# A change to a kernel

A Trainium2 kernel in raw Bass for eight cores. Each change is traced through the code before it is run; then its result is given, and at the end why.

## The inputs

From the reference program:

~~~python
kernel_name = 'mk_recurrent_d1_jaxref_1024_e7d087'
def setup_inputs(seed: int = 0):
    np.random.seed(seed)
    _w = jnp.asarray
    def _L0_attn_setup():
        import jax, jax.numpy as jnp
        import numpy as np
        B, T, V = (4, 4096, 1024)
        NB = 64
        C = 256
        key = jax.random.key(seed)
        ks = jax.random.split(key, 8)
        return {'x': jax.random.normal(ks[0], (B, T, V), dtype=jnp.float32), 'basis': jax.random.normal(ks[1], (V, 2 * NB), dtype=jnp.float32), 'q_coeffs': jax.random.normal(ks[2], (C, 2 * NB), dtype=jnp.float32) * 0.02, 'k_coeffs': jax.random.normal(ks[3], (C, 2 * NB), dtype=jnp.float32) * 0.02, 'v_coeffs': jax.random.normal(ks[4], (C, 2 * NB), dtype=jnp.float32) * 0.02, 'o_coeffs': jax.random.normal(ks[5], (C, 2 * NB), dtype=jnp.float32) * 0.02, 'decay_logit': jnp.float32(3.0), 'out_scale': jnp.float32(0.1)}
    _L0_attn_in = _L0_attn_setup()
    def _L0_ffn_setup():
        import jax, jax.numpy as jnp
        import numpy as np
        B, S, D_MODEL, D_HIDDEN = (4, 2048, 1024, 4096)
        def act_quant(x):
            scale = 127.0 / jnp.clip(jnp.max(jnp.abs(x), axis=-1, keepdims=True), 1e-05)
            return jnp.clip(jnp.round(x * scale), -128, 127) / scale
        def weight_quant(w):
            scale = 1.0 / jnp.clip(jnp.mean(jnp.abs(w)), 1e-05)
            return jnp.clip(jnp.round(w * scale), -1, 1) / scale
        def bit_linear(x, w):
            xq = x + jax.lax.stop_gradient(act_quant(x) - x)
            wq = w + jax.lax.stop_gradient(weight_quant(w) - w)
            return jnp.einsum('bsd,hd->bsh', xq, wq)
        def depthwise_conv1d(x_bcl, w, b):
            y = jax.lax.conv_general_dilated(x_bcl, w, window_strides=(1,), padding=[(1, 1)], dimension_numbers=('NCH', 'OIH', 'NCH'), feature_group_count=x_bcl.shape[1])
            return y + b[None, :, None]
        key = jax.random.key(seed)
        ks = jax.random.split(key, 5)
        lim1 = 1.0 / np.sqrt(D_MODEL)
        lim2 = 1.0 / np.sqrt(D_HIDDEN)
        limc = 1.0 / np.sqrt(3.0)
        return {'x': jax.random.normal(ks[0], (B, S, D_MODEL), dtype=jnp.float32), 'w1': jax.random.uniform(ks[1], (D_HIDDEN, D_MODEL), jnp.float32, -lim1, lim1), 'conv_w': jax.random.uniform(ks[2], (D_HIDDEN, 1, 3), jnp.float32, -limc, limc), 'conv_b': jax.random.uniform(ks[3], (D_HIDDEN,), jnp.float32, -limc, limc), 'w2': jax.random.uniform(ks[4], (D_MODEL, D_HIDDEN), jnp.float32, -lim2, lim2)}
    _L0_ffn_in = _L0_ffn_setup()
    _d = {
        "L0_attn_x": _L0_attn_in["x"],
        "L0_attn_basis": _L0_attn_in["basis"],
        "L0_attn_q_coeffs": _L0_attn_in["q_coeffs"],
        "L0_attn_k_coeffs": _L0_attn_in["k_coeffs"],
        "L0_attn_v_coeffs": _L0_attn_in["v_coeffs"],
        "L0_attn_o_coeffs": _L0_attn_in["o_coeffs"],
        "L0_attn_decay_logit": _L0_attn_in["decay_logit"],
        "L0_attn_out_scale": _L0_attn_in["out_scale"],
        "L0_ffn_w1": _L0_ffn_in["w1"],
        "L0_ffn_conv_w": _L0_ffn_in["conv_w"],
        "L0_ffn_conv_b": _L0_ffn_in["conv_b"],
        "L0_ffn_w2": _L0_ffn_in["w2"],
    }
    _x0 = _d["L0_attn_x"]
    _d["L0_attn_x"] = jax.random.normal(jax.random.fold_in(jax.random.key(seed), 1), (16, 2048, 1024), dtype=_x0.dtype)
    del _x0
    return _d
~~~

## The kernel

This version passes the check below. Parts that the changes do not touch are left out, as marked.

~~~python
import numpy as np
import concourse.bass as bass
import concourse.mybir as mybir
from concourse.bass_utils import run_bass_kernel_spmd
from contextlib import ExitStack
F32 = mybir.dt.float32
BF16 = mybir.dt.bfloat16
F16 = mybir.dt.float16
F8 = mybir.dt.float8e4
I32 = mybir.dt.int32
AF = mybir.ActivationFunctionType
ALU = mybir.AluOpType
AX = mybir.AxisListType
# ... lines 14 to 17 left out
ROWS = NB_BATCH * S_FULL
D = 1024
H = 4096
C = 256
NB = 128
GT = 256
HC = H // 128
DCK = D // 128
HSW = GT + 2
GPB = S_FULL // GT
NG = ROWS // GT
# ... lines 29 to 31 left out
MAGIC = 12582912.0
SEED = float(0x5f3759df)
W1M, SW1, W2M, SW2, LND, DCN, OSC, DVC, DLG, SIG, SE, MSUM = range(12)
VAR, RST, NWT, NMR, MX1, MD1, R1, SCL, MX2, MD2, R2 = range(12, 34, 2)
SCG = 34
# ... lines 37 to 42 left out
def host_consts():
    i = np.arange(128)
    eye = np.eye(128, dtype=np.float32)
    return dict(
        emat=np.maximum(i[:, None] - i[None, :] - 1, 0).astype(np.float32),
        mmat=(i[:, None] > i[None, :]).astype(np.float32),
        eyef=eye,
        onem=np.ones((128, 128), np.float32),
# ... lines 51 to 53 left out
def build_nc():
# ... lines 55 to 57 left out
    for name, shape in [
            ("x", [ROWS, D]), ("basis", [D, NB]), ("basisT", [NB, D]),
            ("qc", [C, NB]), ("kc", [C, NB]), ("vc", [C, NB]),
            ("oc", [C, NB]), ("w1r", [NP, 128, 2048]),
            ("w2r", [NP, 128, 2048]), ("convw", [128, HC * 3]),
            ("convb", [128, HC]), ("dlogit", [1]),
            ("oscale", [1])] + [(k, list(v.shape))
# ... lines 65 to 72 stand in the diff
        return nc.alloc_sbuf_tensor_at("sb_" + name, shape, dtype, offset=offset)
    def sbuf(name, shape, dtype):
        nonlocal top
        size = {F32: 4, I32: 4, BF16: 2, F16: 2, F8: 1}[dtype]
        for s in shape[1:]:
            size *= s
        t = at(name, shape, dtype, top)
        top += (size + 31) // 32 * 32
        return t
    w1q = sbuf("w1q", [128, HC, DCK, 128], F8)
    zone = top
    ring = [sbuf("h%d" % i, [128, HC, HSW], F16) for i in range(3)]
    slot_at = [zone + 16512 * (s // 2) + 8192 * (s % 2) for s in range(6)]
    diag_at = top
    diag = sbuf("diag", [128, HC * 3, 128], F16)
# ... lines 88 to 95 left out
    raw = [at("raw%d" % s, [128, 2048], F32, slot_at[s]) for s in range(14)]
# ... lines 97 to 99 left out
    xqb = sbuf("xqb", [128, 2, D], BF16)
    xqT_at = top
    xqT = [sbuf("xqT%d" % i, [128, DCK, GT], BF16) for i in range(2)]
    basis_f = at("basis_f", [128, DCK, NB], F32, xqT_at)
    basisT_f = at("basisT_f", [128, D], F32, xqT_at + 4096)
    xnT_at = top
    xnT = sbuf("xnT", [128, DCK, GT], BF16)
    coef_f = at("coef_f", [128, 4, 2, NB], F32, xnT_at)
    basis = sbuf("basis", [128, DCK, NB], BF16)
    basisT = sbuf("basisT", [128, D], BF16)
    eyef = sbuf("eyef", [128, 128], F32)
# ... lines 111 to 117 stand in the diff
    mqk = sbuf("mqk", [128, 128], BF16)
    convw = sbuf("convw", [128, HC * 3], F32)
    convb = sbuf("convb", [128, HC], F32)
    cols = sbuf("cols", [128, 40], F32)
    sums = sbuf("sums", [128, 2, 16], F32)
    bst = sbuf("bst", [128, 2, 2, 6], F32)
    mv = sbuf("mv", [128, 2, 2], F32)
    scolb = [sbuf("scolb%d" % i, [128, GT], F32) for i in range(2)]
# ... lines 126 to 132 stand in the diff
    vw = sbuf("vw", [128, 2, 128], BF16)
    xbd = sbuf("xbd", [128, 2, 128], BF16)
# ... lines 135 to 155 stand in the diff
    def col(i, n=1):
        return cols[:, i:i + n]
    def bf(bank):
        return bank[:, 0:512].bitcast(BF16)
    def slot_loads(s, upto):
        order = (PASS1_SLOT + [2, 3] + W2A_SLOT + W2B_SLOT)[:upto]
        return order.count(s)
    N_RE, N_W2A, N_W2B = 16, 18, 34
# ... lines 164 to 168 left out
    def sync_program(y):
        for dst, src in [
                (xin[:, :, :], din["x"][row0(0):row0(0) + GT, :].rearrange(
                    "(a p) d -> p a d", p=128))]:
            y.dma_start(out=dst, in_=src).then_inc(S["xl"], 16)
# ... lines 174 to 186 left out
        for dst, src in consts:
            y.dma_start(out=dst, in_=src,
                        allow_slow_non_contiguous=True).then_inc(S["const"], 16)
# ... lines 190 to 201 left out
        for p in range(-1, NG + 3):
            for m in range(16):
# ... lines 204 to 210 left out
                if 4 <= t < 20:
                    j = t - 4
                    if j < 2:
                        y.wait_ge(S["w1q"], j + 5)
                    else:
                        y.wait_ge(S["ws2"], j - 1)
# ... lines 217 to 219 left out
                if 20 <= t < 36:
                    j = t - 20
                    s = W2B_SLOT[j]
                    if j == 0:
                        y.wait_ge(S["w1q"], 14)
                    elif j < 3:
                        y.wait_ge(S["ws2"], 14 + j)
# ... lines 227 to 229 left out
                    y.dma_start(out=raw[s][:, :], in_=din["w2r"][j]).then_inc(
                        S["raw%d" % s], 16)
                if m in (1, 9) and 0 <= p - 3:
                    i, tl = p - 3, m // 8
                    y.wait_ge(S["fin"], 2 * i + tl + 1)
                    r = row0(i) + tl * 128
                    y.dma_start(out=out_ap[r:r + 128, :],
                                in_=g[:, :]).then_inc(S["st"], 16)
                    if 2 * i + tl + 1 < 2 * NG:
                        load_res(y, 2 * i + tl + 1)
# ... lines 240 to 267 stand in the diff
    def load_x(y, e):
        y.wait_ge(S["xn"], 4 * e)
        y.dma_start(out=xin[:, :, :],
                    in_=din["x"][row0(e):row0(e) + GT, :].rearrange(
                        "(a p) d -> p a d", p=128)).then_inc(S["xl"], 16)
    def load_res(y, k):
        r = row0(k // 2) + (k % 2) * 128
        y.dma_start(out=xres[:, :],
                    in_=din["x"][r:r + 128, :]).then_inc(S["xr"], 16)
    def tensor_program(t):
        t.wait_ge(S["const"], 16 * 16)
        for a, b, o in ((0, 1, 0), (2, 3, 128)):
            for cc in range(2):
                mm = t.matmul(out=psG[:, o:o + 128], lhsT=coef_f[:, a, cc, :],
                              rhs=coef_f[:, b, cc, :], start=(cc == 0),
                              stop=(cc == 1))
        mm.then_inc(S["pcst"], 1)
        t.wait_ge(S["cst"], 1)
        def turn(src, tl, bank, n):
            o = bf(bank)
            for dk in range(DCK):
                mm = t.transpose(out=o[:, dk * 128:(dk + 1) * 128],
                                 in_=src[:, tl, dk * 128:(dk + 1) * 128],
                                 identity=eye_b[:, :])
            mm.then_inc(S["pT"], 1)
        def f1(p, m):
            k = 16 * p + m
            if m == 0:
                t.wait_ge(S["te"], 4 * p + 4)
            if p == 0:
                t.wait_ge(S["w1q"], m + 1)
            if k >= 2:
                t.wait_ge(S["hev"], k - 1)
            for cc in range(2):
                for dk in range(DCK):
                    mm = t.matmul(out=psAB[m % 2][:, cc * 256:(cc + 1) * 256],
                                  lhsT=w1q[:, 2 * m + cc, dk, :],
                                  rhs=xqT[p % 2][:, dk, :],
                                  start=(dk == 0), stop=(dk == DCK - 1))
            mm.then_inc(S["pf1"], 1)
        def cv(i, n):
            if n == 0:
                t.wait_ge(S["rh"], i + 1)
                if i == 2:
                    t.wait_ge(S["re2"], 1)
# ... lines 313 to 319 stand in the diff
                for kk in range(3):
                    mm = t.matmul(out=psCD[n % 2][:, cc * 256:(cc + 1) * 256],
                                  lhsT=diag[:, (2 * n + cc) * 3 + kk, :],
                                  rhs=ring[i % 3][:, 2 * n + cc, kk:kk + GT],
                                  start=(kk == 0), stop=(kk == 2))
            mm.then_inc(S["pcv"], 1)
        def f2(i, k):
            tl, q = k // 8, k % 8
            if tl == 0:
                t.wait_ge(S["hq"], 8 * i + q + 1)
            if q == 0:
                t.wait_ge(S["gate"], 2 * (2 * i + tl))
            for c in range(4 * q, 4 * q + 4):
                for o, bank in ((0, psE), (512, psF)):
                    mm = t.matmul(out=bank[:, 0:512],
                                  lhsT=ring[i % 3][:, c, 1 + tl * 128:
                                                   129 + tl * 128],
                                  rhs=w2q[:, c, o:o + 512],
                                  start=(c == 0), stop=(c == HC - 1))
            mm.then_inc(S["pf2"], 1)
        def sx(i, tl):
            banks = (psH, psG) if tl else (psG, psH)
            t.wait_ge(S["sx"], 2 * (2 * i + tl))
# ... lines 343 to 354 stand in the diff
            e = p + 1
            has_e = 0 <= e < NG
            done = 4 * (p - 3)
            if m in (0, 8) and 0 <= p - 3 < NG:
                sx(p - 3, m // 8)
            if has_e and m == 1:
                t.wait_ge(S["xn"], 4 * e + 2)
# ... lines 362 to 368 stand in the diff
            if has_e and m == 2:
                t.wait_ge(S["xn"], 4 * e + 4)
                if p >= 3:
                    t.wait_ge(S["sx"], done + 2)
# ... lines 373 to 378 stand in the diff
                                  stop=(dk == DCK - 1))
                mm.then_inc(S["pXB"], 1)
            if m == 4 and p == 1:
                t.wait_ge(S["ws2"], 16)
                t.wait_ge(S["te"], 4 * e + 2)
                t.matmul(out=psH[:, 0:16], lhsT=onem[:, :], rhs=sums[:, 1, :],
                         start=True, stop=True).then_inc(S["pm"], 1)
            if m == 4 and 0 <= p - 2 < NG:
                i = p - 2
                t.wait_ge(S["amd"], i + 1)
                if has_e:
                    t.wait_ge(S["te"], 4 * e + 2)
                elif p >= 3:
                    t.wait_ge(S["sx"], done + 2)
                o = psH[:, 0:512].bitcast(F16)
                for tl in range(2):
                    mm = t.transpose(out=o[:, tl * 128:(tl + 1) * 128],
                                     in_=am[:, tl * 128:(tl + 1) * 128],
                                     identity=eye_h[:, :])
# ... lines 398 to 433 stand in the diff
                if not fresh:
                    t.matmul(out=bank[:, 0:128], lhsT=sbf[:, :],
                             rhs=qfT[:, tl * 128:(tl + 1) * 128],
                             start=False, stop=True)
# ... lines 438 to 460 stand in the diff
                if 0 <= p < NG:
                    f1(p, m)
                u = k - 16 - LC
                if 0 <= u < 16 * NG:
                    cv(u // 16, u % 16)
                misc(p, m)
                u = k - 32 - LF
                if 0 <= u < 16 * NG:
                    f2(u // 16, u % 16)
    def vector_program(v):
        n_vs = 0
        def chain(inst):
            nonlocal n_vs
            n_vs += 1
            inst.then_inc(S["vs"], 1)
            v.wait_ge(S["vs"], n_vs)
        def ts(out, in0, s1, s2, op0, op1=None, **kw):
            if op1 is None:
                return v.tensor_scalar(out=out, in0=in0, scalar1=s1, scalar2=s2,
                                       op0=op0, **kw)
            return v.tensor_scalar(out=out, in0=in0, scalar1=s1, scalar2=s2,
                                   op0=op0, op1=op1, **kw)
        v.wait_ge(S["const"], 16 * 16)
# ... lines 484 to 490 left out
        v.tensor_copy(out=wi[:, 0:128], in_=psG[:, 128:256]).then_inc(S["cst"], 1)
        v.wait_ge(S["amsk"], 1)
        v.tensor_tensor(out=dtmask[:, :], in0=dtmask[:, :], in1=mmat[:, :],
                        op=ALU.mult).then_inc(S["cst"], 1)
        v.wait_ge(S["cst"], 2)
        def stats(e, tl):
            v.wait_ge(S["xl"], 16 * (e + 1))
            if tl == 0 and e:
                v.wait_ge(S["nwt"], e)
            for k in range(2):
                inst = v.bn_stats(out=bst[:, tl, k, :],
                                  in_=xin[:, tl, k * 512:(k + 1) * 512])
            chain(inst)
            inst = v.bn_aggr(out=mv[:, tl, :], in_=bst[:, tl, :, :])
# ... lines 505 to 510 left out
            ts(col(RST, 2).bitcast(I32), col(RST, 2).bitcast(I32), -1.0, SEED,
               ALU.mult, ALU.add).then_inc(S["bn"], 1)
        def absmax_x(e, tl):
            v.wait_ge(S["xn"], 4 * e + (1 if tl else 3))
            inst = v.reduce_max(out=col(MX1 + tl), in_=xn32[:, tl, :], axis=AX.X,
                                apply_absolute_value=True)
            if tl == 0:
                chain(inst)
# ... lines 519 to 527 stand in the diff
            chain(ts(xn32[:, tl, :], xn32[:, tl, :], col(R1 + tl), MAGIC,
                     ALU.mult, ALU.add))
            ts(xqb[:, tl, :], xn32[:, tl, :], MAGIC, None,
               ALU.subtract).then_inc(S["xq"], 1)
        def sum_w1(j):
            s = PASS1_SLOT[j]
            v.wait_ge(S["raw%d" % s], 16 * slot_loads(s, j + 1))
            v.reduce_sum(out=sums[:, 0, j:j + 1], in_=raw[s][:, :], axis=AX.X,
                         apply_absolute_value=True).then_inc(S["sum1"], 1)
        def mean_w(w, bank, k):
            v.wait_ge(S["pm"], k)
            chain(v.reduce_sum(out=col(MSUM), in_=bank[:, 0:16], axis=AX.X))
            mslot, sslot = (W2M, SW2) if w else (W1M, SW1)
            chain(ts(col(mslot), col(MSUM), 1.0 / float(D * H), 1e-5,
                     ALU.mult, ALU.max))
            inst = v.reciprocal(out=col(sslot), in_=col(mslot))
            inst.then_inc(S["w2m" if w else "w1m"], 1)
            v.wait_ge(S["w2m" if w else "w1m"], 1)
        def quant_w(w, j):
            if w == 0:
                s = j if j < 14 else j - 12
                dst = w1q[:, 2 * j:2 * j + 2, :, :].rearrange("p a b c -> p (a b c)")
# ... lines 550 to 563 stand in the diff
                v.wait_ge(S["w2q"], 16 if m else 11)
            v.wait_ge(S["pf1"], 16 * p + m + 1)
            v.tensor_tensor(
                out=ring[p % 3][:, 2 * m:2 * m + 2, 1:GT + 1],
                in0=psAB[m % 2][:, 0:512].rearrange("p (a q) -> p a q", a=2),
# ... lines 569 to 608 stand in the diff
                    out=qs[:, :, :], in0=hv,
                    in1=rb.ap().unsqueeze(1).broadcast_to([128, 4, GT]),
                    op=ALU.mult).then_inc(S["qm"], 1)
            else:
                v.wait_ge(S["qm"], 8 * i + k + 1)
                ts(hv, qs[:, :, :], MAGIC, MAGIC, ALU.add,
                   ALU.subtract).then_inc(S["hq"], 1)
        def attention_q(e):
            v.wait_ge(S["v1e"], 3 * e + 3)
            v.tensor_tensor(
                out=qfT[:, :].rearrange("p (a q) -> p a q", a=2),
                in0=psG[:, 0:256].rearrange("p (a q) -> p a q", a=2),
                in1=qrow.ap().unsqueeze(1).broadcast_to([128, 2, 128]),
                op=ALU.mult).then_inc(S["qf"], 1)
        def attention_mask(e):
# ... lines 624 to 635 stand in the diff
            if first(e) and tl == 1:
                inst = v.tensor_copy(out=s32[:, :], in_=bank[:, 128:256])
            else:
                inst = v.scalar_tensor_tensor(
                    out=s32[:, :], in0=s32[:, :], scalar=col(DCN),
                    in1=bank[:, 128:256], op0=ALU.mult, op1=ALU.add)
            inst.then_inc(S["su"], 1)
        def final(i, tl, hh):
            k = 2 * i + tl
            bank = (psG, psH)[hh ^ tl]
            gs = g[:, hh * 512:(hh + 1) * 512]
            v.wait_ge(S["gate"], 2 * k + hh + 1)
            v.wait_ge(S["ps"], 2 * k + hh + 1)
            v.tensor_tensor(out=gs, in0=gs, in1=bank[:, 0:512],
                            op=ALU.mult).then_inc(S["sx"], 1)
        def add_res(i, tl):
            k = 2 * i + tl
            v.wait_ge(S["xr"], 16 * (k + 1))
            v.wait_ge(S["sx"], 2 * k + 2)
            v.tensor_tensor(out=g[:, :], in0=g[:, :], in1=xres[:, :],
                            op=ALU.add).then_inc(S["fin"], 1)
        for p in phases:
            e = p + 1
            has_e = 0 <= e < NG
            has_a = 0 <= p + 2 < NG
            for m in range(16):
# ... lines 662 to 697 left out
                if has_e:
                    if m == 1:
                        absmax_x(e, 1)
                    if m == 2:
                        absmax_x(e, 0)
                        if p >= 0:
                            scale_col(e)
# ... lines 705 to 717 stand in the diff
                    scale_col(0)
    def scalar_program(s):
        def copy(out, in_, **kw):
            return s.activation(out=out, in_=in_, func=AF.Identity, **kw)
        s.wait_ge(S["const"], 16 * 16)
        s.activation(out=col(SIG), in_=col(DLG), func=AF.Sigmoid).then_inc(
            S["acol"], 1)
        s.wait_ge(S["acol"], 1)
        s.activation(out=col(LND), in_=col(SIG), func=AF.Ln).then_inc(S["acol"], 1)
        s.wait_ge(S["acol"], 2)
# ... lines 728 to 730 left out
        s.activation(out=dtmask[:, :], in_=dtmask[:, :], func=AF.Exp,
                     scale=col(LND)).then_inc(S["amsk"], 1)
        s.wait_ge(S["amsk"], 1)
        def norm(e, tl, b16):
            if tl == 1 and not b16:
                s.wait_ge(S["nwt"], e + 1)
                s.wait_ge(S["xl"], 16 * (e + 1))
                if e:
                    s.wait_ge(S["xq"], 2 * e)
                    s.wait_ge(S["pT"], 4 * (e - 1) + 2)
            dst = xnb if b16 else xn32
            copy(dst[:, tl, :], xin[:, tl, :], bias=col(NMR + tl),
                 scale=col(RST + tl)).then_inc(S["xn"], 1)
        def scale_w(w, j):
            if w == 0:
                sl = j if j < 14 else j - 12
                if j >= 14:
                    s.wait_ge(S["raw%d" % sl], 16 * slot_loads(sl, N_RE + j - 13))
                else:
                    s.wait_ge(S["raw%d" % sl], 16 * slot_loads(sl, N_RE))
                s.wait_ge(S["w1m"], 1)
            else:
                sl = W2B_SLOT[j]
                s.wait_ge(S["raw%d" % sl], 16 * slot_loads(sl, N_W2B + j + 1))
                s.wait_ge(S["w2m"], 1)
            copy(raw[sl][:, :], raw[sl][:, :],
                 scale=col(SW2 if w else SW1)).then_inc(
                     S["w2s" if w else "w1s"], 1)
        def sum_w2(j):
            sl = W2A_SLOT[j]
            s.wait_ge(S["raw%d" % sl], 16 * slot_loads(sl, N_W2A + j + 1))
            s.activation(out=raw[sl][:, :], in_=raw[sl][:, :], func=AF.Abs,
                         accum_out=sums[:, 1, j:j + 1]).then_inc(S["ws2"], 1)
        def silu(i, n):
            if n == 0:
                s.wait_ge(S["rh"], min(i + 2, NG))
            s.wait_ge(S["pcv"], 16 * i + n + 1)
            for cc in range(2):
                inst = s.activation(
                    out=ring[i % 3][:, 2 * n + cc, 1:GT + 1],
# ... lines 771 to 780 stand in the diff
                s.activation(out=g[:, hh * 512:(hh + 1) * 512],
                             in_=bank[:, 0:512], func=AF.Silu,
                             scale=col(SCG + 2 * (i % 2) + tl)).then_inc(
                                 S["gate"], 1)
        def turned(e, k):
            tl = 1 - k % 2
# ... lines 787 to 839 stand in the diff
        n_g = 0
        def newton(e):
            gp.wait_ge(S["bn"], e + 1)
            if e:
                gp.wait_ge(S["xn"], 4 * e)
            for _ in range(3):
                step(gp.tensor_tensor(out=col(NWT, 2), in0=col(RST, 2),
                                      in1=col(RST, 2), op=ALU.mult))
# ... lines 848 to 856 left out
            gp.tensor_scalar(out=col(NMR, 2), in0=col(NMR, 2), scalar1=-1.0,
                             scalar2=None, op0=ALU.mult).then_inc(S["nwt"], 1)
        def step(inst):
            nonlocal n_g
            n_g += 1
            inst.then_inc(S["ng"], 1)
            gp.wait_ge(S["ng"], n_g)
        def right_edge(i):
            if first(i):
                if i:
                    gp.wait_ge(S["hev"], 16 * i)
                gp.memset(ring[i % 3][:, :, GT + 1], 0.0).then_inc(S["rh"], 1)
            else:
                gp.wait_ge(S["hev"], 16 * i)
                gp.tensor_copy(out=edge[:, :] if i == 2 else
                               ring[i % 3][:, :, GT + 1],
                               in_=ring[(i - 1) % 3][:, :, 1]).then_inc(S["rh"], 1)
        def left_edge(i, b):
            cs = slice(4 * b, 4 * b + 4)
            if last(i):
                gp.memset(ring[i % 3][:, cs, 0], 0.0).then_inc(S["lh"], 1)
            else:
                gp.wait_ge(S["hev"], 16 * (i + 1) + 2 * b + 2)
                gp.tensor_copy(out=ring[i % 3][:, cs, 0],
                               in_=ring[(i + 1) % 3][:, cs, GT]).then_inc(S["lh"], 1)
        gp.wait_ge(S["cst"], 2)
        for p in phases:
            for m in range(16):
                if m == 0 and 0 <= p < NG and p != 0:
                    right_edge(p)
# ... lines 887 to 899 stand in the diff
                    newton(p + 2)
                if p == 2 and m == 8:
                    gp.wait_ge(S["w2q"], 16)
                    gp.wait_ge(S["rh"], 3)
                    gp.tensor_copy(out=ring[2][:, :, GT + 1],
# ... lines 905 to 913 left out
def kernel(L0_attn_x, L0_attn_basis, L0_attn_q_coeffs, L0_attn_k_coeffs,
# ... lines 915 to 923 left out
    com = dict(
# ... lines 925 to 930 left out
        convw=f32(f32(L0_ffn_conv_w).reshape(HC, 128, 3).transpose(
# ... lines 932 to 946 left out
    return np.concatenate(outs, axis=0)
~~~

## The check

Each version is built for the chip and then run in the instruction-level simulator with its race detector on. The run must end, and the outputs must be finite and agree with the reference within bounds. A version can fail by a data race, a semaphore race, a deadlock, NaN or inf, wrong values, a read of memory that it has not written, or a refusal by the build. The simulator fills memory that was never written with NaN and refuses most reads of bytes that still belong to an earlier tile.

## Change 1, to the kernel above

~~~diff
--- before.py
+++ after.py
@@ -65,8 +65,6 @@
                                 for k, v in host_consts().items()]:
         din[name] = nc.dram_tensor(name, shape, F32, kind="ExternalInput").ap()
     out_ap = nc.dram_tensor("out", [ROWS, D], F32, kind="ExternalOutput").ap()
-    scolD = nc.dram_tensor("scolD", [2, GT], F32, kind="Internal").ap()
-    rD = nc.dram_tensor("rD", [2, GT], F32, kind="Internal").ap()
     ctx = ExitStack()
     top = (nc.sbuf_base + 31) // 32 * 32
     def at(name, shape, dtype, offset):
@@ -111,7 +109,6 @@
     eye_b = sbuf("eye_b", [128, 128], BF16)
     eye_h = sbuf("eye_h", [128, 128], F16)
     onem = sbuf("onem", [128, 128], F32)
-    mmat = sbuf("mmat", [128, 128], F32)
     dtmask = sbuf("dtmask", [128, 128], F32)
     qrow = sbuf("qrow", [128, 128], F32)
     wi = sbuf("wi", [128, 256], BF16)
@@ -126,7 +123,11 @@
     rb = sbuf("rb", [128, GT], F32)
     edge = sbuf("edge", [128, HC], F16)
     am = sbuf("am", [128, GT], F16)
-    amt = sbuf("amt", [128, GT], F16)
+    absb = sbuf("absb", [128, 4, GT], F16)
+    acc_at = top
+    acc = sbuf("acc", [128, 4, GT], F16)
+    mmat = at("mmat", [128, 128], F32, acc_at)
+    dg = sbuf("dg", [128, 2, 128], F32)
     xbT = sbuf("xbT", [128, GT], BF16)
     qmT = sbuf("qmT", [128, GT], BF16)
     qfT = sbuf("qfT", [128, GT], BF16)
@@ -135,21 +136,22 @@
     at_sb = sbuf("at", [128, 2, 128], BF16)
     s32 = sbuf("s32", [128, 128], F32)
     sbf = sbuf("sbf", [128, 128], BF16)
-    uT = [sbuf("uT%d" % i, [128, 2, 128], BF16) for i in range(5)]
+    uT = [sbuf("uT%d" % i, [128, 2, 128], BF16) for i in range(4)]
     assert top <= nc.sbuf_usable_end, top
+    print("top",top,nc.sbuf_usable_end)
     ps = {k: ctx.enter_context(nc.psum_tensor("ps" + k, [128, 512], F32))
           for k in "ABCDEFGH"}
     psAB = [ps["A"], ps["B"]]
     psCD = [ps["C"], ps["D"]]
     psE, psF, psG, psH = ps["E"], ps["F"], ps["G"], ps["H"]
-    names = ["const", "xl", "xr", "st", "scw", "sbc", "rw", "rbc",
+    names = ["const", "xl", "xr", "st",
              "vs", "cst", "sum1", "w1m", "w1q", "w2m", "w2q", "bn", "xq",
-             "scol", "hev", "amd", "r2", "qm", "hq", "qf", "att", "su", "sx",
-             "fin", "amr",
-             "pcst", "pm", "pf1", "pcv", "pf2", "pT", "pXB", "pAM", "pV1",
-             "pV0", "pU", "ps",
-             "acol", "amsk", "w1s", "ws2", "w2s", "xn", "te", "xbe", "v1e",
-             "v0e", "ue", "sb", "sil", "gate",
+             "dgs", "hev", "amd", "dgr", "qm", "hq", "qf", "att", "su", "sx",
+             "fin", "acc",
+             "pcst", "pm", "pf1", "pcv", "pf2", "pT", "pXB", "pSB", "pAM",
+             "pRB", "pV1", "pV0", "pU", "ps",
+             "acol", "amsk", "w1s", "ws2", "w2s", "xn", "te", "xbe", "scb", "rbe",
+             "abs", "v1e", "v0e", "ue", "sb", "sil", "gate",
              "nwt", "ng", "dg", "lh", "rh", "re2"]
     names += ["raw%d" % s for s in range(14)]
     S = {n: ctx.enter_context(nc.semaphore("s_" + n)) for n in names}
@@ -240,28 +242,6 @@
                 if p == 2 and m == 10:
                     y.wait_ge(S["w2q"], 16)
                     load_res(y, 0)
-                e = p + 1
-                if 0 <= e < NG and m == (3 if p >= 0 else 15):
-                    y.wait_ge(S["scol"], e + 1)
-                    y.dma_start(out=scolD[e % 2].rearrange("(t p) -> p t", p=128),
-                                in_=col(SCL, 2),
-                                allow_slow_non_contiguous=True).then_inc(
-                                    S["scw"], 16)
-                    y.wait_ge(S["scw"], 16 * (e + 1))
-                    y.dma_start(out=scolb[e % 2][:, :],
-                                in_=scolD[e % 2].partition_broadcast(128)
-                                ).then_inc(S["sbc"], 16)
-                i = p - 2
-                if 0 <= i < NG and m == 5:
-                    y.wait_ge(S["r2"], i + 1)
-                    y.dma_start(out=rD[i % 2].rearrange("(t p) -> p t", p=128),
-                                in_=col(R2, 2),
-                                allow_slow_non_contiguous=True).then_inc(
-                                    S["rw"], 16)
-                    y.wait_ge(S["rw"], 16 * (i + 1))
-                    y.dma_start(out=rb[:, :],
-                                in_=rD[i % 2].partition_broadcast(128)
-                                ).then_inc(S["rbc"], 16)
                 if p >= 0 and m == 14 and p + 3 < NG:
                     load_x(y, p + 3)
         y.wait_ge(S["st"], 16 * 2 * NG)
@@ -313,7 +293,7 @@
             if n % 2 == 0:
                 t.wait_ge(S["lh"], 8 * i + n // 2 + 1)
             if i == 0:
-                t.wait_ge(S["dg"], 2 * n + 2)
+                t.wait_ge(S["dg"], n // 2 + 1)
             if 16 * i + n >= 2:
                 t.wait_ge(S["sil"], 16 * i + n - 1)
             for cc in range(2):
@@ -343,12 +323,11 @@
             if tl == 0:
                 t.wait_ge(S["te"], min(4 * (i + 3) + 4, 4 * NG))
             else:
-                t.wait_ge(S["ue"], min(2 * (i + 4) + 1, 2 * NG))
-                t.wait_ge(S["su"], min(2 * (i + 4) + 1, 2 * NG))
+                t.wait_ge(S["rbe"], min(i + 2, NG))
+                t.wait_ge(S["v0e"], min(2 * (i + 4) + 2, 2 * NG))
                 t.wait_ge(S["att"], min(i + 5, NG))
-                t.wait_ge(S["amr"], min(i + 2, NG))
             for hh in range(2):
-                t.matmul(out=banks[hh][:, 0:512], lhsT=uT[i % 5][:, tl, :],
+                t.matmul(out=banks[hh][:, 0:512], lhsT=uT[i % 4][:, tl, :],
                          rhs=basisT[:, hh * 512:(hh + 1) * 512],
                          start=True, stop=True).then_inc(S["ps"], 1)
         def misc(p, m):
@@ -362,7 +341,7 @@
                 if e:
                     t.wait_ge(S["te"], 4 * e)
                 if p == 0:
-                    t.wait_ge(S["w1m"], 1)
+                    t.wait_ge(S["scb"], 1)
                 if p >= 3:
                     t.wait_ge(S["sx"], done + 1)
                 turn(xnb, 1, psG, 0)
@@ -373,6 +352,11 @@
                 turn(xnb, 0, psH, 1)
             if has_e and m == 3:
                 t.wait_ge(S["te"], 4 * e + 2)
+                if e:
+                    t.wait_ge(S["dgs"], e + 1)
+                    t.matmul(out=psG[:, 256:512], lhsT=onem[:, :],
+                             rhs=dg[:, :, :], start=True,
+                             stop=True).then_inc(S["pSB"], 1)
                 for dk in range(DCK):
                     mm = t.matmul(out=psG[:, 0:256], lhsT=basis[:, dk, :],
                                   rhs=xnT[:, dk, :], start=(dk == 0),
@@ -398,36 +382,42 @@
                 mm.then_inc(S["pAM"], 1)
             if has_e and m == 5:
                 t.wait_ge(S["xbe"], e + 1)
+                if e:
+                    t.wait_ge(S["scb"], e + 1)
                 t.matmul(out=psG[:, 0:256], lhsT=mqk[:, :], rhs=xbT[:, :],
                          start=True, stop=True)
                 t.matmul(out=psG[:, 256:512], lhsT=xbT[:, 128:256], rhs=wi[:, :],
                          start=True, stop=True).then_inc(S["pV1"], 1)
-            if has_e and m == 6:
+            if m == 6 and 0 <= p - 2 < NG:
+                t.wait_ge(S["dgr"], p - 1)
+                t.matmul(out=psH[:, 0:256], lhsT=onem[:, :], rhs=dg[:, :, :],
+                         start=True, stop=True).then_inc(S["pRB"], 1)
+            if has_e and m == 7:
                 t.wait_ge(S["v1e"], 3 * e + 3)
-                if p == 1:
-                    t.wait_ge(S["w2m"], 1)
-                if p >= 2:
-                    t.wait_ge(S["amr"], p - 1)
-                t.matmul(out=psH[:, 0:256], lhsT=xbT[:, 0:128], rhs=wi[:, :],
+                t.wait_ge(S["qf"], e + 1)
+                t.matmul(out=psG[:, 0:256], lhsT=xbT[:, 0:128], rhs=wi[:, :],
                          start=True, stop=True)
                 for tl in range(2):
-                    mm = t.matmul(out=psH[:, 256 + tl * 128:384 + tl * 128],
+                    mm = t.matmul(out=psG[:, 256 + tl * 128:384 + tl * 128],
                                   lhsT=xbT[:, tl * 128:(tl + 1) * 128],
                                   rhs=qmT[:, tl * 128:(tl + 1) * 128],
                                   start=True, stop=True)
                 mm.then_inc(S["pV0"], 1)
-            if has_e and m in (7, 9):
-                tl = 1 if m == 7 else 0
-                bank = psG if tl else psH
+            if has_e and m in (9, 11):
+                tl = 1 if m == 9 else 0
+                bank = psH if tl else psG
                 t.wait_ge(S["att"], e + 1)
-                t.wait_ge(S["qf"], e + 1)
                 t.wait_ge(S["v0e"], 2 * e + 2)
                 if tl == 0:
                     t.wait_ge(S["sb"], 2 * e + 1)
-                    if p >= 3:
-                        t.wait_ge(S["sx"], done + 3)
                 elif e:
                     t.wait_ge(S["sb"], 2 * e)
+                if p == 1:
+                    t.wait_ge(S["w2m"], 1)
+                if p == 2:
+                    t.wait_ge(S["rbe"], 1)
+                if p >= 3:
+                    t.wait_ge(S["sx"], done + (3 if tl else 4))
                 fresh = first(e) and tl == 1
                 mm = t.matmul(out=bank[:, 0:128], lhsT=vw[:, tl, :],
                               rhs=at_sb[:, tl, :], start=True, stop=fresh)
@@ -438,23 +428,24 @@
                 t.matmul(out=bank[:, 128:256], lhsT=xbd[:, tl, :],
                          rhs=vw[:, tl, :], start=True,
                          stop=True).then_inc(S["pU"], 1)
-            if has_e and m == 10:
+            if has_e and m == 12:
                 t.wait_ge(S["xq"], 2 * e + 1)
                 t.wait_ge(S["ue"], 2 * e + 1)
                 t.wait_ge(S["su"], 2 * e + 1)
-                if p >= 3:
-                    t.wait_ge(S["sx"], done + 4)
-                turn(xqb, 1, psG, 2)
-            if has_e and m == 11:
+                turn(xqb, 1, psH, 2)
+            if has_e and m == 13:
                 t.wait_ge(S["xq"], 2 * e + 2)
                 t.wait_ge(S["ue"], 2 * e + 2)
                 t.wait_ge(S["su"], 2 * e + 2)
-                turn(xqb, 0, psH, 3)
+                turn(xqb, 0, psG, 3)
             if p == -1 and m == 15:
                 t.wait_ge(S["sum1"], 16)
-                t.wait_ge(S["te"], 3)
+                t.wait_ge(S["te"], 4)
                 t.matmul(out=psG[:, 0:16], lhsT=onem[:, :], rhs=sums[:, 0, :],
                          start=True, stop=True).then_inc(S["pm"], 1)
+                t.wait_ge(S["dgs"], 1)
+                t.matmul(out=psG[:, 256:512], lhsT=onem[:, :], rhs=dg[:, :, :],
+                         start=True, stop=True).then_inc(S["pSB"], 1)
         for p in phases:
             for m in range(16):
                 k = 16 * p + m
@@ -519,9 +510,19 @@
                 chain(ts(col(MD1, 2), col(MX1, 2), 1e-5, 1.0 / 127.0,
                          ALU.max, ALU.mult))
                 chain(v.reciprocal(out=col(R1, 2), in_=col(MD1, 2)))
+        def spread(c):
+            return v.tensor_tensor(
+                out=dg[:, :, :],
+                in0=eyef.ap().unsqueeze(1).broadcast_to([128, 2, 128]),
+                in1=col(c, 2).unsqueeze(2).broadcast_to([128, 2, 128]),
+                op=ALU.mult)
         def scale_col(e):
-            ts(col(SCL, 2), col(MD1, 2), col(W1M), None,
-               ALU.mult).then_inc(S["scol"], 1)
+            chain(ts(col(SCL, 2), col(MD1, 2), col(W1M), None, ALU.mult))
+            if e >= 4:
+                v.wait_ge(S["pRB"], e - 3)
+            elif e:
+                v.wait_ge(S["pSB"], e)
+            spread(SCL).then_inc(S["dgs"], 1)
         def quant_x(e, tl):
             if e:
                 v.wait_ge(S["pT"], 4 * e)
@@ -550,14 +551,24 @@
             else:
                 s = W2B_SLOT[j]
                 dst = w2q[:, 2 * j:2 * j + 2, :].rearrange("p a b -> p (a b)")
-            v.wait_ge(S["w2s" if w else "w1s"], j + 1)
+            if w == 0 and j % 2:
+                v.wait_ge(S["raw%d" % s], 16 * slot_loads(
+                    s, N_RE + j - 13 if j >= 14 else N_RE))
+                chain(ts(raw[s][:, :], raw[s][:, :], col(SW1), MAGIC,
+                         ALU.mult, ALU.add))
+                chain(ts(raw[s][:, :], raw[s][:, :], MAGIC - 1.0, MAGIC + 1.0,
+                         ALU.max, ALU.min))
+                ts(dst, raw[s][:, :], MAGIC, None, ALU.subtract,
+                   saturate=False).then_inc(S["w1q"], 1)
+                return
+            v.wait_ge(S["w2s" if w else "w1s"], j + 1 if w else j // 2 + 1)
             chain(ts(raw[s][:, :], raw[s][:, :], MAGIC, MAGIC - 1.0,
                      ALU.add, ALU.max))
             ts(dst, raw[s][:, :], MAGIC + 1.0, MAGIC, ALU.min, ALU.subtract,
                saturate=False).then_inc(S["w2q" if w else "w1q"], 1)
         def evict(p, m):
             if m == 0:
-                v.wait_ge(S["sbc"], 16 * (p + 1))
+                v.wait_ge(S["scb"], p + 1)
             if p >= 3:
                 v.wait_ge(S["pf2"], 16 * (p - 3) + 8 + m // 2 + 1)
             if p == 2 and m in (0, 7):
@@ -569,40 +580,41 @@
                 in1=scolb[p % 2].ap().unsqueeze(1).broadcast_to([128, 2, GT]),
                 op=ALU.mult).then_inc(S["hev"], 1)
         def absmax_h(i, b):
-            v.wait_ge(S["sil"], 16 * i + 2 * b + 2)
-            src = ring[i % 3][:, 4 * b:4 * b + 4, 1:GT + 1].rearrange(
-                "p c t -> p t c")
-            if b == 0 and i:
-                v.wait_ge(S["pAM"], i)
-            chain(v.tensor_reduce(out=(amt if b else am)[:, :], in_=src, axis=AX.X,
-                                  op=ALU.max, apply_absolute_value=True))
-            if b:
-                inst = v.tensor_tensor(out=am[:, :], in0=am[:, :], in1=amt[:, :],
-                                       op=ALU.max)
-                if b == 7:
-                    inst.then_inc(S["amd"], 1)
-                else:
-                    chain(inst)
+            if b == 0:
+                return
+            v.wait_ge(S["abs"], 8 * i + b + 1)
+            v.tensor_tensor(out=acc[:, :, :], in0=acc[:, :, :],
+                            in1=absb[:, :, :], op=ALU.max).then_inc(S["acc"], 1)
+            v.wait_ge(S["acc"], 7 * i + b)
+            if b == 7:
+                chain(v.tensor_tensor(out=acc[:, 0:2, :], in0=acc[:, 0:2, :],
+                                      in1=acc[:, 2:4, :], op=ALU.max))
+                if i:
+                    v.wait_ge(S["pAM"], i)
+                v.tensor_tensor(out=am[:, :], in0=acc[:, 0, :], in1=acc[:, 1, :],
+                                op=ALU.max).then_inc(S["amd"], 1)
+                v.wait_ge(S["amd"], i + 1)
         def row_scale(i):
             v.wait_ge(S["pAM"], i + 1)
-            inst = v.tensor_reduce(
+            chain(v.tensor_reduce(
                 out=col(MX2, 2),
                 in_=psH[:, 0:128].bitcast(F16).rearrange("p (a q) -> p a q", a=2),
-                axis=AX.X, op=ALU.max)
-            inst.then_inc(S["amr"], 1)
-            v.wait_ge(S["amr"], i + 1)
+                axis=AX.X, op=ALU.max))
             chain(ts(col(MD2, 2), col(MX2, 2), 1e-5, 1.0 / 127.0,
                      ALU.max, ALU.mult))
-            v.reciprocal(out=col(R2, 2), in_=col(MD2, 2)).then_inc(S["r2"], 1)
+            chain(v.reciprocal(out=col(R2, 2), in_=col(MD2, 2)))
             if i >= 2:
                 v.wait_ge(S["gate"], 4 * (i - 1))
-            chain(ts(col(SCG + 2 * (i % 2), 2), col(MD2, 2), col(W2M), None,
-                     ALU.mult))
+            ts(col(SCG + 2 * (i % 2), 2), col(MD2, 2), col(W2M), None, ALU.mult)
+            v.wait_ge(S["pSB"], min(i + 4, NG))
+            if i + 4 > NG:
+                v.wait_ge(S["pRB"], i)
+            spread(R2).then_inc(S["dgr"], 1)
         def quant_h(i, k, half):
             hv = ring[i % 3][:, 4 * k:4 * k + 4, 1:GT + 1]
             if half == 0:
                 if k == 0:
-                    v.wait_ge(S["rbc"], 16 * (i + 1))
+                    v.wait_ge(S["rbe"], i + 1)
                 if 8 * i + k:
                     v.wait_ge(S["hq"], 8 * i + k)
                 v.tensor_tensor(
@@ -624,12 +636,12 @@
             v.wait_ge(S["v0e"], 2 * e + 2)
             v.tensor_tensor(
                 out=at_sb[:, :, :],
-                in0=psH[:, 256:512].rearrange("p (a q) -> p a q", a=2),
+                in0=psG[:, 256:512].rearrange("p (a q) -> p a q", a=2),
                 in1=dtmask.ap().unsqueeze(1).broadcast_to([128, 2, 128]),
                 op=ALU.mult).then_inc(S["att"], 1)
         def state(e, tl):
             k = 2 * e + (0 if tl else 1)
-            bank = psG if tl else psH
+            bank = psH if tl else psG
             v.wait_ge(S["pU"], k + 1)
             if k:
                 v.wait_ge(S["sb"], k)
@@ -705,13 +717,14 @@
                     if m == 4:
                         quant_x(e, 1)
                     if m == 5:
+                        quant_x(e, 0)
+                    if m == 6:
                         attention_q(e)
-                    if m == 6:
-                        quant_x(e, 0)
+                    if m == 7:
                         attention_mask(e)
-                    if m == 7:
+                    if m == 9:
                         state(e, 1)
-                    if m == 9:
+                    if m == 11:
                         state(e, 0)
                 if p == -1 and m == 15:
                     mean_w(0, psG, 1)
@@ -771,10 +784,28 @@
                     in_=psCD[n % 2][:, cc * 256:(cc + 1) * 256], func=AF.Silu,
                     bias=convb[:, 2 * n + cc:2 * n + cc + 1])
             inst.then_inc(S["sil"], 1)
+        def magnitudes(i, b):
+            if b >= 2:
+                s.wait_ge(S["acc"], 7 * i + b - 1)
+            elif i:
+                s.wait_ge(S["amd"], i)
+            s.wait_ge(S["sil"], 16 * i + 2 * b + 2)
+            s.activation(out=(absb if b else acc)[:, :, :],
+                         in_=ring[i % 3][:, 4 * b:4 * b + 4, 1:GT + 1],
+                         func=AF.Abs).then_inc(S["abs"], 1)
+        def row_out(dst, src, ready, e, done):
+            s.wait_ge(S[ready], e + 1)
+            copy(dst[:, :], src).then_inc(S[done], 1)
+        def state_out(e, tl):
+            n = 2 * e + (0 if tl else 1)
+            s.wait_ge(S["su"], n + 1)
+            copy(uT[e % 4][:, tl, :],
+                 (psH if tl else psG)[:, 0:128]).then_inc(S["ue"], 1)
+            copy(sbf[:, :], s32[:, :]).then_inc(S["sb"], 1)
         def gates(i, tl):
             k = 2 * i + tl
             s.wait_ge(S["pf2"], 16 * i + 8 * tl + 8)
-            s.wait_ge(S["r2"], i + 1)
+            s.wait_ge(S["dgr"], i + 1)
             if k:
                 s.wait_ge(S["st"], 16 * k)
             for hh, bank in enumerate((psE, psF)):
@@ -787,53 +818,57 @@
             dst = xqT[e % 2] if k >= 2 else xnT
             s.wait_ge(S["pT"], 4 * e + k + 1)
             copy(dst[:, :, tl * 128:(tl + 1) * 128],
-                 bf(psH if k % 2 else psG).rearrange("p (a q) -> p a q", a=DCK)
+                 bf(psH if k in (1, 2) else psG).rearrange("p (a q) -> p a q", a=DCK)
                  ).then_inc(S["te"], 1)
         for p in phases:
             e = p + 1
             has_e = 0 <= e < NG
             for m in range(16):
                 k = 16 * p + m
-                if p == 0:
+                if p == 0 and m % 2 == 0:
                     if m == 0:
                         scale_w(0, 0)
-                    if m < 15:
-                        scale_w(0, m + 1)
+                    if m < 14:
+                        scale_w(0, m + 2)
                 if 0 <= k - 5 < 16:
                     sum_w2(k - 5)
                 if 0 <= k - 22 < 16:
                     scale_w(1, k - 22)
                 if m in (0, 8) and 0 <= p - 3 < NG:
                     gates(p - 3, m // 8)
+                if has_e and m in (10, 12):
+                    state_out(e, 1 if m == 10 else 0)
                 u = k - 16 - LC
                 if 0 <= u < 16 * NG:
                     silu(u // 16, u % 16)
+                    if u % 2:
+                        magnitudes(u // 16, u % 16 // 2)
                 if has_e:
                     if m in (1, 2):
                         turned(e, m - 1)
                     if m == 3:
                         s.wait_ge(S["pXB"], e + 1)
                         copy(xbT[:, :], psG[:, 0:256]).then_inc(S["xbe"], 1)
+                        if e:
+                            row_out(scolb[e % 2], psG[:, 256:512], "pSB", e, "scb")
                     if m == 5:
                         s.wait_ge(S["pV1"], e + 1)
                         copy(qmT[:, :], psG[:, 0:256]).then_inc(S["v1e"], 1)
                         copy(vw[:, 1, :], psG[:, 256:384]).then_inc(S["v1e"], 1)
                         copy(xbd[:, 1, :], psG[:, 384:512],
                              scale=col(DVC)).then_inc(S["v1e"], 1)
-                    if m == 6:
+                if m == 6 and 0 <= p - 2 < NG:
+                    row_out(rb, psH[:, 0:256], "pRB", p - 2, "rbe")
+                if has_e:
+                    if m == 7:
                         s.wait_ge(S["pV0"], e + 1)
-                        copy(vw[:, 0, :], psH[:, 0:128]).then_inc(S["v0e"], 1)
-                        copy(xbd[:, 0, :], psH[:, 128:256],
+                        copy(vw[:, 0, :], psG[:, 0:128]).then_inc(S["v0e"], 1)
+                        copy(xbd[:, 0, :], psG[:, 128:256],
                              scale=col(DVC)).then_inc(S["v0e"], 1)
-                    if m in (7, 9):
-                        tl = 1 if m == 7 else 0
-                        n = 2 * e + (0 if tl else 1)
-                        s.wait_ge(S["su"], n + 1)
-                        copy(uT[e % 5][:, tl, :],
-                             (psG if tl else psH)[:, 0:128]).then_inc(S["ue"], 1)
-                        copy(sbf[:, :], s32[:, :]).then_inc(S["sb"], 1)
-                    if m in (10, 11):
-                        turned(e, m - 8)
+                    if m in (12, 13):
+                        turned(e, m - 10)
+                if p == -1 and m == 15:
+                    row_out(scolb[0], psG[:, 256:512], "pSB", 0, "scb")
                 if 0 <= p + 2 < NG and 10 <= m < 14:
                     norm(p + 2, 1 - (m - 10) // 2, (m - 10) % 2 == 1)
     def gpsimd_program(gp):
@@ -887,13 +922,13 @@
                 if p == 0 and m == 12:
                     right_edge(0)
                     gp.wait_ge(S["w1q"], 9)
-                    for c in range(HC):
-                        for kk in range(3):
-                            inst = gp.tensor_scalar(
-                                out=diag[:, 3 * c + kk, :], in0=eye_h[:, :],
-                                scalar1=convw[:, 3 * c + kk:3 * c + kk + 1],
-                                scalar2=None, op0=ALU.mult)
-                        inst.then_inc(S["dg"], 1)
+                    for b in range(8):
+                        gp.tensor_tensor(
+                            out=diag[:, 12 * b:12 * b + 12, :],
+                            in0=eyef.ap().unsqueeze(1).broadcast_to([128, 12, 128]),
+                            in1=convw[:, 12 * b:12 * b + 12].unsqueeze(2
+                                ).broadcast_to([128, 12, 128]),
+                            op=ALU.mult).then_inc(S["dg"], 1)
                 if 1 <= p <= NG and m % 2 == 1:
                     left_edge(p - 1, m // 2)
                 if m == 4 and 0 <= p + 2 < NG:
~~~

### Trace

1. The diff in order.
   - DRAM `scolD`, `rD` and their sync DMAs go.
   - `mmat` becomes an alias of `acc`. `amt` goes; `absb`, `acc`, `dg` arrive. `uT` has 4 buffers, not 5.
   - Semaphores `scw/sbc/scol/rw/rbc/r2/amr` go; `dgs/dgr/acc/pSB/pRB/scb/rbe/abs` arrive. `dg` remains a semaphore name.
   - TensorE: ones-matmul of `dg` broadcasts the scales into psG[256:512] or psH[0:256]; the V0, state and turn steps move banks and m slots.
   - VectorE: `spread`, w1 quantised half on VectorE, `absmax_h` on `acc`, `row_scale`, bank swaps.
   - GpSimd: diag built in 8 broadcast multiplies.

2. Space. Added: absb 4·256·2 = 2048, acc 2048, dg 1024. Removed: mmat 512, amt 512, one uT 512. Net growth is 3584 bytes per partition. The full total cannot be formed, since allocations are left out; the printed assert decides it at build. A `print("top", ...)` suggests that the margin was watched. Not settled by the printed lines.

3. `mmat` over `acc`: the const DMA writes 512 bytes at `acc_at`, and VectorE reads it in the `dtmask` product, then waits `cst`≥2. The first writer of `acc` is ScalarE `magnitudes(0,0)`, which waits `sil`≥2, behind conv, behind `hev`, produced by VectorE after that product. Ordered.

4. Does `dg` the SBUF tensor clash with semaphore `dg`? The tensor is "sb_dg", the semaphore "s_dg". Distinct. Diag: conv n waits `dg`≥n//2+1; block b covers 12 rows of diag = chunks 4b..4b+3, and conv n uses chunks 2n, 2n+1, so b = n//2. Correct. eyef F32 times convw to F16 on GpSimd, SBUF only; legal.

5. Prologue, p=-1, e=0. VectorE m=2 calls `absmax_x(0,0)`; `scale_col(0)` runs after `mean_w(0, psG, 1)` at m=15. It needs `pm`≥1. TensorE at m=15 waits sum1≥16, te≥4, issues the sums matmul into psG[0:16] with `pm`, then waits `dgs`≥1, then the matmul into psG[256:512]. VectorE reads psG[0:16] before `spread`, whose increment follows through chains, so the second matmul follows the read. ScalarE at p=-1, m=15 row_out(scolb[0]) waits pSB≥1. At p=0, m=1 TensorE waits `scb`≥1 before turn into psG. `f1(0,0)` touches psAB. te≥4: turned(0,3) at m=13 read psG, so psG is free. Closed.

6. `dg` has two users: scales (dgs) and r2 (dgr). In steady p: scale_col(e) at m=2 for p≥0, and row_scale(p-2) later at m near 4. scale_col(e) with e≥4 (p≥3) waits pRB≥e-3 = p-2, meaning row p-3 was broadcast. For 1≤e≤3, pSB≥e: the previous scale was broadcast. At e=3 (p=2) no row has yet spread before it, because row_scale(0) runs at p=2 after m=2. Good. row_scale(i), p=i+2, waits pSB≥min(i+4,NG): scale e=p+1=i+3 makes count i+4. Good. When i+4>NG also pRB≥i. Good. TensorE order: pSB at m=3, pRB at m=6. row_scale needs pAM from m=4. No cycle.

7. m=3 TensorE: `dgs`≥e+1, matmul into psG[256:512], then basis into psG[0:256], both `start`; nothing accumulates across the other in that bank except the dk chain, whose first_mm comes after the pSB matmul. The zero region clears bits only. psG had held turn 0 data, read by turned(e,0); `te`≥4e+2 covers both. But ScalarE row_out reads psG[256:512] after pSB, while TensorE writes psG[0:256]? In ScalarE, `pXB` is waited first, then xbT copied, then row_out. VectorE does not read psG then. pXB comes after pSB, so both reads follow all writes. Then m=5 waits `xbe` and, for e, `scb`≥e+1. Closed; no bank conflict.

8. scolb[e%2] overwritten at m=3 of p=e-1; last reader evict(e-2) finished by p=e-2... evict(p-1) m=15 comes before evict p; e-2 = p-1. Does anything order ScalarE's write after that read? dgs≥e+1 is incremented by VectorE after evict(p-1,15) in program order, with `scale_col`'s chains completing after. Ordered through VectorE's queue.

9. m=6: psH[0:256] with pRB. Prior reader of psH: row_scale reads psH[0:128]; `dgr`≥i+1 follows that via chain. rb's earlier readers: quant_h(i-1) `qm`. row_out for i writes rb at m=6 of p=i+2. quant_h(i-1) half 0 instructions must be done; VectorE spread(R2) for i follows them only if they precede it in VectorE order. The phase loop lines for quant_h and row_scale placement are left out, and so is the placement of absmax_h; f2(i-1,7) needs hq≥8i and is scheduled at k = 16(i-1)+7+32+LF, before p=i+2 by pipeline order plausibly. The former DMA relied on r2 in the same place, so the order is the same: r2 and dgr both come from row_scale.

10. m=7: V0 into psG waits v1e≥3e+3 and qf≥e+1. attention_q reads psG[0:256], and ScalarE copies of psG are covered by v1e. VectorE m=5 runs quant_x(e,0), m=6 attention_q, m=7 attention_mask reading psG[256:512] after v0e≥2e+2, so ScalarE is done with psG then. State tl=1 in psH at m=9: waits att, v0e, sb, and rbe. For p=2 rbe≥1; for p≥3 sx≥done+3, i.e. sx(p-3, 1) at m=8 first product, hh=0 → banks (psH,psG): psH read by final hh=0 tl=1, bank (psG,psH)[0^1]=psH. Correct; tl=0 in psG needs done+4. psH at p≥3 with rbe: sx tl=1 waits rbe≥min(i+2,NG); i+2 = p-1 rows, i.e. row p-2. Good. For p=1 w2m≥1: psH[0:16] read by mean_w.

11. sx tl=1 at m=8 waits v0e≥2(i+4)+2 = 2e+2, att≥i+5=e+1: psG free. tl=0 at m=0: banks psG, psH, te≥4(i+3)+4=4e where e=p+1; i+4=e. Good, all turns of e-1 done.

12. state_out(e,1) on ScalarE at m=10, TensorE state at m=9 and 11. TensorE m=11 tl=0 waits sb≥2e+1: from state_out at m=10. ScalarE order m=10: gates at m=8 (before) need pf2 16i+8 or 16i+16. gates(p-3,1) at m=8 needs f2 k=15 of i... pre-existing. uT[e%4]: sx(i) reads uT[i%4] at p=i+3 m=0 and m=8; writer at m=10 of the same p writes e=i+4 with i%4 = e%4. Tile tl=1 at m=10: last reader sx(i,1) at m=8 on TensorE. state_out waits su≥2e+1, VectorE state after pU≥2e+1, TensorE matmul after sx in order. MATMULs complete in program order, so ordered. The tl=0 write at m=12 likewise.

13. turned(e,2): tl=1, psH, at m=12; turn(xqb,1) psH after ue≥2e+1, su≥2e+1. In ScalarE state_out(e,0) is issued at m=12 before turned. State_out tl=0 waits su≥2e+2, from TensorE m=11. Fine. turned(e,3) psG after ue≥2e+2.
   turned mapping k in (1,2) → psH; k 0, 3 → psG. Matches.

14. VectorE needs for xq: quant_x(e,1) m=4 then quant_x(e,0) m=5. quant_x(e,·) waits pT≥4e. norm(p+2) later. Fine.

15. absmax_h / magnitudes: `magnitudes(i,b)` b=0 writes acc after amd≥i; b=1 writes absb. b≥2 waits acc≥7i+b-1, the maximum for b-1. For b=1 at i>0: absb's last reader was acc increment 7i, before amd≥i, waited at b=0 on ScalarE. VectorE b waits abs≥8i+b+1, and acc from b=0 is the same queue, abs counts both. VectorE's last reads of acc precede amd. Deadlock? ScalarE b=2 waits VectorE b=1, called at left-out slots. If VectorE were to call absmax_h(i,b) just after silu 2b+1, each wait points backward. The calls existed before, waiting on `sil` at the same places; ScalarE runs one b at most two conv units later.

16. amd ordering: am written at b=7 after pAM≥i. am fp16 Abs max is exact. Pre-SiLU not involved; `magnitudes` follows silu in sil≥16i+2b+2, and VectorE quant_h comes after amd. Values match.

17. w1 split. scale_w at p=0: m=0 gives 0, 2; m=2 → 4; ... m=12 → 14. Eight calls; quant_w even j waits w1s≥j//2+1. Odd j: VectorE multiplies by SW1, adds MAGIC, clamps MAGIC±1, subtracts. Same values. Slot reload: sync waits w1q j+5 onwards; j=14, 15 use slots 2, 3 with raw loads at N_RE+1, +2. Those reloads wait on lines left out, but formerly w1q as well. SW1 for VectorE comes from mean_w's own wait `w1m`. sum_w2 on ScalarE uses raw slots loaded after w1q, so w1 data is not overwritten.

18. row_scale's `ts(SCG)` is now unchained, followed by spread(R2) with dgr. gates waits dgr≥i+1 and reads SCG: the increment is on the later VectorE instruction. Is SCG's completion covered? VectorE is strict FIFO and completions follow; the race detector's view of same-engine order is the point. Other code (`bn_stats` then chain of only the last) relies on the same form, so a later increment covers earlier ones. MD2 read there is chained before. spread reads R2, chained; dg free via pSB. spread of next call: scale_col rewrites dg after pRB.

19. `mm` into psG[256:512] F32 with K=128: eye·value columns sum with zeros, exact in fp32 matmul. rhs dg[:, :, :] is [128,2,128] against out [128,256], while `w1q` style operands are 2-D. Counts match at 256, within 512.

20. Forecast. The riskiest access is the shared `dg` buffer, closed by the `pSB`/`pRB` waits in `scale_col` and `row_scale`; next is the psG read at m=3, closed by `scb`. The space sum stays open at build, and the placement of quant_h is hidden. No printed line leads to a failure; a pass is expected.

Verdict before the run: it passes the check (chance of passing: 72 in 100).

### Result

The version passed the check.

## Why change 1 passed

A near version failed with a data race:

~~~text
PsumBankConflict: PSUM bank conflict (core 0): PE WRITE(psG) and the earlier Activation READ(psG) both use PSUM bank 6, partitions 0-31, and nothing orders them: the earlier instruction is Activation instruction #35 and engine PE is only synchronized with Activation instructions through #34.
Prior Instruction I-13551 : ACT Activation out=[dt.bfloat16@sb_xbT_101_set:[[256, 128], [1, 256]]] in=[dt.float32@psG_set:[[512, 128], [1, 256]], 0, 1, 0] func=ActivationFunctionType.Identity  update:S[s_xbe]++1
[cut]
~~~

From that version to this one:

~~~diff
--- before.py
+++ after.py
@@ -353,4 +353,9 @@
             if has_e and m == 3:
                 t.wait_ge(S["te"], 4 * e + 2)
+                if e:
+                    t.wait_ge(S["dgs"], e + 1)
+                    t.matmul(out=psG[:, 256:512], lhsT=onem[:, :],
+                             rhs=dg[:, :, :], start=True,
+                             stop=True).then_inc(S["pSB"], 1)
                 for dk in range(DCK):
                     mm = t.matmul(out=psG[:, 0:256], lhsT=basis[:, dk, :],
@@ -358,9 +363,4 @@
                                   stop=(dk == DCK - 1))
                 mm.then_inc(S["pXB"], 1)
-                if e:
-                    t.wait_ge(S["dgs"], e + 1)
-                    t.matmul(out=psG[:, 256:512], lhsT=onem[:, :],
-                             rhs=dg[:, :, :], start=True,
-                             stop=True).then_inc(S["pSB"], 1)
             if m == 4 and p == 1:
                 t.wait_ge(S["ws2"], 16)
@@ -519,6 +519,6 @@
         def scale_col(e):
             chain(ts(col(SCL, 2), col(MD1, 2), col(W1M), None, ALU.mult))
-            if e >= 3:
-                v.wait_ge(S["pRB"], min(e - 2, NG))
+            if e >= 4:
+                v.wait_ge(S["pRB"], e - 3)
             elif e:
                 v.wait_ge(S["pSB"], e)
~~~

The place most likely to break is bank psG at m == 3, where two products share one bank: `psG[:, 256:512]` for the scale broadcast and `psG[:, 0:256]` for the basis product. ScalarE copies `xbT` from `psG[:, 0:256]` as soon as `pXB` reaches e+1.

In the near version the broadcast matmul stood after `mm.then_inc(S["pXB"], 1)`, and its only new wait was `dgs`. Nothing made it wait for `xbe`. The message names the Activation read of psG that writes `sb_xbT` and increments `s_xbe`. The PE write is cut from the message, but the moved matmul is the only PE write to psG between the increment of `pXB` and the wait for `xbe` at m == 5.

The columns are disjoint, but the rule goes by bank. The PSUM page says two engines on one bank and 32-partition quadrant collide whatever the address, and the message agrees ("PSUM bank 6, partitions 0-31").

In the passing version the broadcast is issued before the basis matmuls. TensorE matmuls complete in program order, so `pXB` implies that both writes have ended. ScalarE then makes both reads, and the next PE writes to psG, at m == 5, wait for `xbe` and for `scb`.

The other changed lines, in `scale_col`, remove a second fault that the message does not report. At e = 3 the near version waited for `pRB` to reach 1. TensorE first raises `pRB` at p == 2, m == 6, and before that, at m == 3, it waits for the `dgs` increment that this same `scale_col` call has yet to make. Had the run come that far, the two engines would have waited for each other.

On a chip. No chip run of this version is shown, and a pass in the simulator leaves that open.

The trace in hindsight. Step 7 decided it: "pXB comes after pSB, so both reads follow all writes", with the `xbe` and `scb` waits at m == 5. That is exactly the order that the near version lacked, though step 20 ranked the shared `dg` buffer above it. Step 6's case e = 3 is the first that the changed wait in `scale_col` mends.

The pass settles step 2's open space sum (growth recounted: 5120 added less 1536 removed is 3584 bytes) and, for the simulator, steps 8, 9 and 15.

Steps 6, 8, 9 and 15 rested on left-out lines for where `row_scale`, `evict`, `quant_h` and `absmax_h` are called. Step 18 leaned partly on the form already used by `bn_stats`, and step 19's "exact in fp32 matmul" was a guess.

To carry over. When a change adds a matmul into unused columns of a PSUM bank that another engine reads, check that the matmul is issued before the increment that releases that reader, or waits for the read to end; disjoint columns do not separate the accesses.
